# A change to a kernel

A Trainium2 kernel in Tile for eight cores. Each change is traced through the code before it is run; then its result is given, and at the end why.

## The inputs

From the reference program:

~~~python
kernel_name = 'mk_adj_preln_d1_adj_r2_b2a7dd'
_drawn_inputs = setup_float32
def setup_float32(seed: int=0):
    np.random.seed(seed)
    _w = jnp.asarray
    def _rec_inputs():
        import jax
        import jax.numpy as jnp
        _gk = jax.random.key(0)
        x = 7.22e-05 + 1 * jax.random.normal(jax.random.fold_in(_gk, 1), (4096, 512), jnp.float32)
        _a = jax.random.bernoulli(jax.random.fold_in(_gk, 2), 0.00195312, (4096, 4096))
        _a = jnp.logical_or(_a, jnp.swapaxes(_a, -1, -2))
        _a = jnp.logical_or(_a, jnp.eye(4096, dtype=bool))
        _af = _a.astype(jnp.float32)
        adj = _af
        return (x, adj)
    x, adj = _rec_inputs()
    def _L0_gnn_setup():
        import jax, jax.numpy as jnp
        import numpy as np
        N = 4096
        D = 512
        key = jax.random.key(0)
        ks = jax.random.split(key, 13)
        w_scale = 1.0 / np.sqrt(D)
        inp = {'query': jax.random.normal(ks[0], (N, D), dtype=jnp.float32), 'key': jax.random.normal(ks[1], (N, D), dtype=jnp.float32), 'value': jax.random.normal(ks[2], (N, D), dtype=jnp.float32), 'adj_matrix': jax.random.randint(ks[3], (N, N), 0, 2).astype(jnp.float32), 'Wq': jax.random.normal(ks[4], (D, D), dtype=jnp.float32) * w_scale, 'bq': jax.random.normal(ks[5], (D,), dtype=jnp.float32) * 0.01, 'Wk': jax.random.normal(ks[6], (D, D), dtype=jnp.float32) * w_scale, 'bk': jax.random.normal(ks[7], (D,), dtype=jnp.float32) * 0.01, 'Wv': jax.random.normal(ks[8], (D, D), dtype=jnp.float32) * w_scale, 'bv': jax.random.normal(ks[9], (D,), dtype=jnp.float32) * 0.01, 'Wm': jax.random.normal(ks[10], (D, D), dtype=jnp.float32) * w_scale, 'bm': jax.random.normal(ks[11], (D,), dtype=jnp.float32) * 0.01}
        return inp
    _L0_gnn_all = _L0_gnn_setup()
    _L0_gnn_in = {k: v for k, v in _L0_gnn_all.items() if k in ('key', 'value', 'Wq', 'bq', 'Wk', 'bk', 'Wv', 'bv', 'Wm', 'bm')}
    del _L0_gnn_all
    return {'x': x, 'adj': adj, 'L0_gnn_key': _L0_gnn_in['key'], 'L0_gnn_value': _L0_gnn_in['value'], 'L0_gnn_Wq': _L0_gnn_in['Wq'], 'L0_gnn_bq': _L0_gnn_in['bq'], 'L0_gnn_Wk': _L0_gnn_in['Wk'], 'L0_gnn_bk': _L0_gnn_in['bk'], 'L0_gnn_Wv': _L0_gnn_in['Wv'], 'L0_gnn_bv': _L0_gnn_in['bv'], 'L0_gnn_Wm': _L0_gnn_in['Wm'], 'L0_gnn_bm': _L0_gnn_in['bm']}
def setup_float32(seed=0):
    import zlib
    import numpy as np
    out = dict(_drawn_inputs(seed))
    spreads = {}
    factors = {'L0_gnn_bq': 64.0, 'L0_gnn_bk': 64.0, 'L0_gnn_bv': 6.089, 'L0_gnn_bm': 5.69}
    for name, (base, spread) in spreads.items():
        noise = np.random.default_rng([zlib.crc32(name.encode()), seed]).standard_normal(out[name].shape)
        drawn = base * np.exp(spread * noise) if base else spread * noise
        out[name] = jnp.asarray(drawn.astype(out[name].dtype))
    for name, factor in factors.items():
        out[name] = (out[name] * factor).astype(out[name].dtype)
    return out
def setup_inputs():
    return {k: jnp.asarray(v).astype(jnp.bfloat16) for k, v in setup_float32(0).items()}
~~~

## The kernel

This version passes the check below.

~~~python
import concourse.bass as bass
from concourse import mybir
from concourse.masks import make_identity
BF = mybir.dt.bfloat16
F32 = mybir.dt.float32
ACT = mybir.ActivationFunctionType
ALU = mybir.AluOpType
AX = mybir.AxisListType
N, D, P, R = 4096, 512, 128, 8
ROWS = N // R
NT = ROWS // P
DC = D // P
MC = N // P
NEG = -1e9
SCALE = 1.0 / 64.0 / NEG
THR = 1e-5 / 1e9
EPS = 1e-5
def input_shard_spec():
    rows = ("core_a", "core_b", "hbm")
    return {"x": (rows, None), "adj": (rows, None)}
def kernel(tc, ins, outs):
    nc = tc.nc
    x, adj = ins["x"], ins["adj"]
    key, value = ins["L0_gnn_key"], ins["L0_gnn_value"]
    Wq, Wk, Wv, Wm = (ins["L0_gnn_W" + c] for c in "qkvm")
    bq, bk, bv, bm = (ins["L0_gnn_b" + c] for c in "qkvm")
    out = outs[0]
    groups = [list(range(R))]
    with (
        tc.sbuf_pool(name="const", bufs=1) as cp,
        tc.sbuf_pool(name="small", bufs=2) as sp,
        tc.sbuf_pool(name="hp", bufs=4) as hp,
        tc.psum_pool(name="ps_s", bufs=4) as ps_s,
        tc.psum_pool(name="ps_m", bufs=2) as ps_m,
        tc.psum_pool(name="ps_u", bufs=2) as ps_u,
    ):
        xs = cp.tile([P, NT, D], BF, name="xs")
        wq = cp.tile([P, DC, D], BF, name="wq")
        wk = cp.tile([P, DC, D], BF, name="wk")
        wv = cp.tile([P, DC, D], BF, name="wv")
        wmT = cp.tile([P, DC, D], BF, name="wmT")
        keyT = cp.tile([P, DC, N], BF, name="keyT")
        adjs = cp.tile([P, NT, N], BF, name="adjs")
        vals = cp.tile([P, MC, D], BF, name="vals")
        bcol = cp.tile([P, 3, DC], BF, name="bcol")
        bm_row = cp.tile([1, D], BF, name="bm_row")
        tbs = [cp.tile([P, N], F32, name=f"tb{t}") for t in range(NT)]
        order = tc.manual_schedule(
            engines={
                mybir.EngineType.PE, mybir.EngineType.DVE, mybir.EngineType.Activation, mybir.EngineType.SP
            }
        )
        order.__enter__()
        warm = cp.tile([P, D], BF, name="warm")
        nc.vector.memset(warm[:], 0.0)
        brow = cp.tile([3 * DC, P], BF, name="brow")
        for c in range(2):
            sl = slice(2 * c, 2 * c + 2)
            rw = slice(c * 256, c * 256 + 256)
            nc.scalar.dma_start(out=wq[:, sl, :], in_=Wq[rw, :].rearrange("(c p) d -> p c d", p=P))
            nc.sync.dma_start(out=wk[:, sl, :], in_=Wk[rw, :].rearrange("(c p) d -> p c d", p=P))
        nc.gpsimd.dma_start(out=xs[:, 0, :], in_=x[0:P, :])
        nc.gpsimd.dma_start(out=xs[:, 1, :], in_=x[P : 2 * P, :])
        for i, b in enumerate((bq, bk, bv)):
            nc.gpsimd.dma_start(out=brow[i * DC : (i + 1) * DC, :], in_=b.rearrange("(c p) -> c p", p=P))
        nc.gpsimd.dma_start(out=xs[:, 2:, :], in_=x[2 * P :, :].rearrange("(t p) d -> p t d", p=P))
        nc.gpsimd.dma_start(out=bm_row[:], in_=bm[None, :])
        adj_r = adj.rearrange("(t p) m -> p t m", p=P)
        for g in range(8):
            cols = slice(g * 512, (g + 1) * 512)
            nc.sync.dma_start_transpose(out=keyT[:, :, cols], in_=key[cols, :])
            nc.sync.dma_start(out=adjs[:, 0:2, cols], in_=adj_r[:, 0:2, cols])
        def load_adj(t, half):
            cols = slice(half * 2048, half * 2048 + 2048)
            nc.sync.dma_start(out=adjs[:, t, cols], in_=adj_r[:, t, cols])
        val_r = value.rearrange("(c p) d -> p c d", p=P)
        def load_value(g):
            nc.sync.dma_start(out=vals[:, g * 4 : (g + 1) * 4, :], in_=val_r[:, g * 4 : (g + 1) * 4, :])
        load_adj(2, 0)
        load_adj(2, 1)
        load_value(0)
        load_adj(3, 0)
        load_adj(3, 1)
        load_value(1)
        load_value(2)
        ident = cp.tile([P, P], BF, name="ident")
        make_identity(nc, ident[:])
        ones = cp.tile([1, P], BF, name="ones")
        nc.gpsimd.memset(ones[:], 1.0)
        epst = cp.tile([P, 1], F32, name="epst")
        nc.vector.memset(epst[:], EPS)
        hT = cp.tile([P, DC, ROWS], BF, name="hT")
        mv = cp.tile([P, NT, 2], F32, name="mv")
        rstd = cp.tile([P, NT], F32, name="rstd")
        nmr = cp.tile([P, NT], F32, name="nmr")
        def stats(t):
            st = hp.tile([P, 6], F32, name="st")
            nc.vector.bn_stats(out=st[:], in_=xs[:, t, :])
            nc.vector.bn_aggr(out=mv[:, t, :], in_=st[:])
            tt = slice(t, t + 1)
            nc.scalar.activation(out=rstd[:, tt], in_=mv[:, t, 1:2], func=ACT.Sqrt, bias=epst[:], scale=1.0)
        def normalize(t):
            tt = slice(t, t + 1)
            nc.vector.reciprocal(out=rstd[:, tt], in_=rstd[:, tt])
            nc.vector.scalar_tensor_tensor(
                out=nmr[:, tt], in0=mv[:, t, 0:1], scalar=-1.0, in1=rstd[:, tt], op0=ALU.mult, op1=ALU.mult
            )
            h = hp.tile([P, D], BF, name="h")
            nc.scalar.activation(
                out=h[:], in_=xs[:, t, :], func=ACT.Relu, bias=nmr[:, tt], scale=rstd[:, tt]
            )
            return h
        def transpose_h(t, h):
            pt = ps_m.tile([P, DC, P], BF, name="pt", tag="m")
            for c in range(DC):
                nc.tensor.transpose(pt[:, c, :], h[:, c * P : (c + 1) * P], ident[:])
            nc.vector.tensor_copy(out=hT[:, :, t * P : (t + 1) * P], in_=pt[:])
        stats(0)
        stats(1)
        h0 = normalize(0)
        h1 = normalize(1)
        m1 = cp.tile([P, DC, D], BF, name="m1")
        pw = ps_u.tile([P, D], F32, name="pw", tag="pu")
        def keep_warm(n):
            for _ in range(n):
                nc.tensor.matmul(pw[:], warm[:, 0:P], warm[:], start=True, stop=True)
        keep_warm(10)
        pm = [ps_s.tile([P, D], F32, name="ps", tag="ps") for _ in range(DC)]
        def m1_part(c):
            for i in range(DC):
                nc.tensor.matmul(
                    pm[i][:], wq[:, c, i * P : (i + 1) * P], wk[:, c, :], start=c == 0, stop=c == DC - 1
                )
        m1_part(0)
        m1_part(1)
        transpose_h(0, h0)
        m1_part(2)
        m1_part(3)
        nc.vector.tensor_copy(out=m1[:, 0, :], in_=pm[0][:])
        nc.scalar.copy(out=m1[:, 1, :], in_=pm[1][:])
        pbt = ps_m.tile([P, 3 * DC], BF, name="pbt", tag="m")
        nc.tensor.transpose(pbt[:], brow[:], ident[0 : 3 * DC, 0 : 3 * DC])
        nc.vector.tensor_copy(out=bcol[:].rearrange("p a b -> p (a b)"), in_=pbt[:])
        nc.vector.tensor_copy(out=m1[:, 2, :], in_=pm[2][:])
        nc.scalar.copy(out=m1[:, 3, :], in_=pm[3][:])
        transpose_h(1, h1)
        bqwk = cp.tile([P, DC], F32, name="bqwk")
        w1 = cp.tile([P, DC], BF, name="w1")
        pb = ps_m.tile([P, 2, DC], F32, name="pb", tag="m")
        for w, b in ((wk, 0), (wq, 1)):
            for i in range(DC):
                for c in range(DC):
                    nc.tensor.matmul(
                        pb[:, b, i : i + 1], w[:, c, i * P : (i + 1) * P], bcol[:, b, c : c + 1],
                        start=c == 0, stop=c == DC - 1,
                    )
        nc.vector.tensor_scalar(out=bqwk[:], in0=pb[:, 0, :], scalar1=SCALE, scalar2=None, op0=ALU.mult)
        nc.vector.tensor_copy(out=w1[:], in_=pb[:, 1, :])
        keep_warm(4)
        bqb = cp.tile([P, DC, P], BF, name="bqb")
        bvb = cp.tile([P, DC, P], BF, name="bvb")
        nc.gpsimd.tensor_copy(out=bqb[:], in_=bcol[:, 0, :].unsqueeze(2).to_broadcast([P, DC, P]))
        nc.gpsimd.tensor_copy(out=bvb[:], in_=bcol[:, 2, :].unsqueeze(2).to_broadcast([P, DC, P]))
        qT = cp.tile([P, DC, ROWS], BF, name="qT")
        crow = cp.tile([P, NT], F32, name="crow")
        def project_q(t):
            tt = slice(t * P, (t + 1) * P)
            pq = ps_m.tile([P, DC, P], F32, name="pq", tag="m")
            for i in range(DC):
                for c in range(DC):
                    nc.tensor.matmul(
                        pq[:, i, :], m1[:, c, i * P : (i + 1) * P], hT[:, c, tt],
                        start=c == 0, stop=c == DC - 1,
                    )
            nc.vector.scalar_tensor_tensor(
                out=qT[:, :, tt], in0=pq[:], scalar=SCALE,
                in1=bqwk[:].unsqueeze(2).to_broadcast([P, DC, P]), op0=ALU.mult, op1=ALU.add,
            )
            pc = ps_m.tile([P, 1], F32, name="pc", tag="m")
            for c in range(DC):
                nc.tensor.matmul(pc[:], hT[:, c, tt], w1[:, c : c + 1], start=c == 0, stop=False)
            for c in range(DC):
                nc.tensor.matmul(pc[:], bqb[:, c, :], bcol[:, 1, c : c + 1], start=False, stop=c == DC - 1)
            nc.vector.tensor_scalar(
                out=crow[:, t : t + 1], in0=pc[:], scalar1=SCALE, scalar2=None, op0=ALU.mult
            )
        stats(2)
        project_q(0)
        h2 = normalize(2)
        project_q(1)
        sm = cp.tile([P, NT], F32, name="sm")
        rs = cp.tile([P, NT], F32, name="rs")
        mx = cp.tile([P, NT, 4], F32, name="mx")
        MW = 1024
        def scores(t, j):
            cols = slice(j * 512, j * 512 + 512)
            ps = ps_s.tile([P, D], F32, name="ps", tag="ps")
            for c in range(DC):
                nc.tensor.matmul(
                    ps[:], qT[:, c, t * P : (t + 1) * P], keyT[:, c, cols], start=c == 0, stop=c == DC - 1
                )
            nc.vector.scalar_tensor_tensor(
                out=tbs[t][:, cols], in0=ps[:], scalar=crow[:, t : t + 1], in1=adjs[:, t, cols],
                op0=ALU.add, op1=ALU.mult,
            )
            if j % 2:
                cols = slice(j // 2 * MW, (j // 2 + 1) * MW)
                nc.scalar.activation(out=adjs[:, t, cols], in_=tbs[t][:, cols], func=ACT.Abs)
        def mask(t, g):
            cols = slice(g * MW, (g + 1) * MW)
            flag, tb = adjs[:, t, cols], tbs[t][:, cols]
            nc.vector.tensor_scalar(out=flag, in0=flag, scalar1=THR, scalar2=None, op0=ALU.is_lt)
            nc.vector.tensor_tensor_reduce(
                out=tb, in0=flag, in1=tb, op0=ALU.add, op1=ALU.max,
                scale=NEG, scalar=-3e38, accum_out=mx[:, t, g : g + 1],
            )
        pT = [None] * NT
        def softmax(t):
            nm = sp.tile([P, 1], F32, name="nm")
            nc.vector.tensor_reduce(out=nm[:], in_=mx[:, t, :], axis=AX.X, op=ALU.max, negate=True)
            nc.scalar.activation(
                out=adjs[:, t, :], in_=tbs[t][:], func=ACT.Exp, bias=nm[:], scale=1.0, accum_out=sm[:, t : t + 1]
            )
            pT[t] = tbs[t][:].bitcast(BF)[:, 0:N].rearrange("p (c n) -> p c n", n=P)
            nc.sync.dma_start_transpose(out=pT[t], in_=adjs[:, t, :])
        stats(3)
        scores(0, 0)
        scores(1, 0)
        h3 = normalize(3)
        transpose_h(2, h2)
        project_q(2)
        scores(0, 1)
        scores(1, 1)
        transpose_h(3, h3)
        project_q(3)
        for j in range(2, 8):
            scores(0, j)
            scores(1, j)
            if j in (3, 5, 7):
                mask(0, (j - 3) // 2)
        m2 = wq
        xb = tbs[0][:, N // 2 :].rearrange("p (t d) -> p t d", d=D)
        def combine_out():
            for i in range(DC):
                p2 = ps_m.tile([P, D], F32, name="p2", tag="m")
                for c in range(DC):
                    nc.tensor.matmul(
                        p2[:], wv[:, c, i * P : (i + 1) * P], wmT[:, c, :], start=c == 0, stop=c == DC - 1
                    )
                nc.scalar.copy(out=m2[:, i, :], in_=p2[:])
            pbm = ps_m.tile([P, D], F32, name="pbm", tag="m")
            for c in range(DC):
                nc.tensor.matmul(pbm[:], bvb[:, c, :], wmT[:, c, :], start=c == 0, stop=False)
            nc.tensor.matmul(pbm[:], ones[:], bm_row[:], start=False, stop=True)
            for t in range(NT):
                nc.vector.tensor_tensor(out=xb[:, t, :], in0=xs[:, t, :], in1=pbm[:], op=ALU.add)
        pus = [None] * NT
        def pv(t, k):
            if k == 0:
                pus[t] = ps_u.tile([P, D], F32, name="pu", tag="pu")
            for c in range(k * 8, k * 8 + 8):
                nc.tensor.matmul(pus[t][:], pT[t][:, c, :], vals[:, c, :], start=c == 0, stop=c == MC - 1)
        us, uTs = [None] * NT, [None] * NT
        def u_evac(t):
            nc.vector.reciprocal(out=rs[:, t : t + 1], in_=sm[:, t : t + 1])
            us[t] = sp.tile([P, D], BF, name="u")
            nc.vector.tensor_scalar(
                out=us[t][:], in0=pus[t][:], scalar1=rs[:, t : t + 1], scalar2=None, op0=ALU.mult
            )
        def u_transpose(t):
            put = ps_m.tile([P, DC, P], BF, name="put", tag="m")
            for c in range(DC):
                nc.tensor.transpose(put[:, c, :], us[t][:, c * P : (c + 1) * P], ident[:])
            uTs[t] = sp.tile([P, DC, P], BF, name="uT")
            nc.vector.tensor_copy(out=uTs[t][:], in_=put[:])
        dst = out.rearrange("(r t p) f -> t p r f", r=R, t=NT)
        def project_out(t):
            po = ps_m.tile([P, D], F32, name="po", tag="m")
            for c in range(DC):
                nc.tensor.matmul(po[:], uTs[t][:, c, :], m2[:, c, :], start=c == 0, stop=c == DC - 1)
            o = sp.tile([P, D], BF, name="o")
            nc.vector.tensor_tensor(out=o[:], in0=po[:], in1=xb[:, t, :], op=ALU.add)
            every = keyT[:, t, :].rearrange("p (r f) -> p r f", r=R)
            with tc.collective(replica_groups=groups, shared_outs=[every], sems=1) as cc:
                (recv,) = cc.sems
                inc = cc.remote_dma_broadcast_einops(
                    every, o[:], remote_sem=recv, repeat="R p f -> S p R f"
                )
                cc.wait_inc(recv, inc, acquire=[every])
            nc.sync.dma_start(out=dst[t], in_=every)
        scores(2, 0)
        mask(0, 3)
        softmax(0)
        scores(2, 1)
        scores(2, 2)
        scores(2, 3)
        mask(1, 0)
        scores(2, 4)
        scores(2, 5)
        mask(1, 1)
        scores(2, 6)
        scores(2, 7)
        for g in range(3, 6):
            load_value(g)
        scores(3, 0)
        mask(1, 2)
        scores(3, 1)
        scores(3, 2)
        mask(1, 3)
        softmax(1)
        pv(0, 0)
        scores(3, 3)
        scores(3, 4)
        mask(2, 0)
        pv(0, 1)
        scores(3, 5)
        mask(2, 1)
        pv(0, 2)
        scores(3, 6)
        scores(3, 7)
        load_value(6)
        load_value(7)
        nc.sync.dma_start(out=wv[:], in_=Wv.rearrange("(c p) d -> p c d", p=P))
        nc.sync.dma_start_transpose(out=wmT[:], in_=Wm[:, :])
        mask(2, 2)
        mask(2, 3)
        softmax(2)
        pv(1, 0)
        for g in range(4):
            mask(3, g)
        softmax(3)
        pv(0, 3)
        u_evac(0)
        pv(1, 1)
        pv(1, 2)
        u_transpose(0)
        pv(1, 3)
        u_evac(1)
        combine_out()
        u_transpose(1)
        pv(2, 0)
        project_out(0)
        pv(2, 1)
        project_out(1)
        pv(2, 2)
        pv(2, 3)
        u_evac(2)
        pv(3, 0)
        u_transpose(2)
        pv(3, 1)
        project_out(2)
        pv(3, 2)
        pv(3, 3)
        u_evac(3)
        u_transpose(3)
        project_out(3)
        order.__exit__(None, None, None)
~~~

## The check

Each version is built for the chip and then run in the instruction-level simulator with its race detector on. The run must end, and the outputs must be finite and agree with the reference within bounds. A version can fail by a data race, a semaphore race, a deadlock, NaN or inf, wrong values, a read of memory that it has not written, or a refusal by the build. The simulator fills memory that was never written with NaN and refuses most reads of bytes that still belong to an earlier tile. Tile gives a tile its slot at its first write; tiles of one tag take their slots in the order in which the code first writes them, while other ready work may be reordered; a deadlock over slots is found when the kernel is built.

## Change 1, to the kernel above

~~~diff
--- before.py
+++ after.py
@@ -60,9 +60,9 @@
             nc.scalar.dma_start(out=wq[:, sl, :], in_=Wq[rw, :].rearrange("(c p) d -> p c d", p=P))
             nc.sync.dma_start(out=wk[:, sl, :], in_=Wk[rw, :].rearrange("(c p) d -> p c d", p=P))
         nc.gpsimd.dma_start(out=xs[:, 0, :], in_=x[0:P, :])
-        nc.gpsimd.dma_start(out=xs[:, 1, :], in_=x[P : 2 * P, :])
         for i, b in enumerate((bq, bk, bv)):
             nc.gpsimd.dma_start(out=brow[i * DC : (i + 1) * DC, :], in_=b.rearrange("(c p) -> c p", p=P))
+        nc.gpsimd.dma_start(out=xs[:, 1, :], in_=x[P : 2 * P, :])
         nc.gpsimd.dma_start(out=xs[:, 2:, :], in_=x[2 * P :, :].rearrange("(t p) d -> p t d", p=P))
         nc.gpsimd.dma_start(out=bm_row[:], in_=bm[None, :])
         adj_r = adj.rearrange("(t p) m -> p t m", p=P)
@@ -77,12 +77,13 @@
         def load_value(g):
             nc.sync.dma_start(out=vals[:, g * 4 : (g + 1) * 4, :], in_=val_r[:, g * 4 : (g + 1) * 4, :])
         load_adj(2, 0)
+        nc.sync.dma_start(out=wv[:], in_=Wv.rearrange("(c p) d -> p c d", p=P))
+        nc.sync.dma_start_transpose(out=wmT[:], in_=Wm[:, :])
         load_adj(2, 1)
-        load_value(0)
         load_adj(3, 0)
         load_adj(3, 1)
+        load_value(0)
         load_value(1)
-        load_value(2)
         ident = cp.tile([P, P], BF, name="ident")
         make_identity(nc, ident[:])
         ones = cp.tile([1, P], BF, name="ones")
@@ -116,8 +117,8 @@
                 nc.tensor.transpose(pt[:, c, :], h[:, c * P : (c + 1) * P], ident[:])
             nc.vector.tensor_copy(out=hT[:, :, t * P : (t + 1) * P], in_=pt[:])
         stats(0)
+        h0 = normalize(0)
         stats(1)
-        h0 = normalize(0)
         h1 = normalize(1)
         m1 = cp.tile([P, DC, D], BF, name="m1")
         pw = ps_u.tile([P, D], F32, name="pw", tag="pu")
@@ -133,9 +134,9 @@
                 )
         m1_part(0)
         m1_part(1)
-        transpose_h(0, h0)
         m1_part(2)
         m1_part(3)
+        transpose_h(0, h0)
         nc.vector.tensor_copy(out=m1[:, 0, :], in_=pm[0][:])
         nc.scalar.copy(out=m1[:, 1, :], in_=pm[1][:])
         pbt = ps_m.tile([P, 3 * DC], BF, name="pbt", tag="m")
@@ -156,7 +157,6 @@
                     )
         nc.vector.tensor_scalar(out=bqwk[:], in0=pb[:, 0, :], scalar1=SCALE, scalar2=None, op0=ALU.mult)
         nc.vector.tensor_copy(out=w1[:], in_=pb[:, 1, :])
-        keep_warm(4)
         bqb = cp.tile([P, DC, P], BF, name="bqb")
         bvb = cp.tile([P, DC, P], BF, name="bvb")
         nc.gpsimd.tensor_copy(out=bqb[:], in_=bcol[:, 0, :].unsqueeze(2).to_broadcast([P, DC, P]))
@@ -176,7 +176,7 @@
                 out=qT[:, :, tt], in0=pq[:], scalar=SCALE,
                 in1=bqwk[:].unsqueeze(2).to_broadcast([P, DC, P]), op0=ALU.mult, op1=ALU.add,
             )
-            pc = ps_m.tile([P, 1], F32, name="pc", tag="m")
+            pc = ps_u.tile([P, 1], F32, name="pc", tag="pu")
             for c in range(DC):
                 nc.tensor.matmul(pc[:], hT[:, c, tt], w1[:, c : c + 1], start=c == 0, stop=False)
             for c in range(DC):
@@ -223,31 +223,33 @@
             )
             pT[t] = tbs[t][:].bitcast(BF)[:, 0:N].rearrange("p (c n) -> p c n", n=P)
             nc.sync.dma_start_transpose(out=pT[t], in_=adjs[:, t, :])
+        scores(0, 0)
         stats(3)
-        scores(0, 0)
         scores(1, 0)
+        transpose_h(2, h2)
+        scores(0, 1)
         h3 = normalize(3)
-        transpose_h(2, h2)
         project_q(2)
-        scores(0, 1)
         scores(1, 1)
         transpose_h(3, h3)
+        scores(0, 2)
         project_q(3)
-        for j in range(2, 8):
+        scores(1, 2)
+        for j in range(3, 8):
             scores(0, j)
             scores(1, j)
             if j in (3, 5, 7):
                 mask(0, (j - 3) // 2)
         m2 = wq
         xb = tbs[0][:, N // 2 :].rearrange("p (t d) -> p t d", d=D)
-        def combine_out():
-            for i in range(DC):
-                p2 = ps_m.tile([P, D], F32, name="p2", tag="m")
-                for c in range(DC):
-                    nc.tensor.matmul(
-                        p2[:], wv[:, c, i * P : (i + 1) * P], wmT[:, c, :], start=c == 0, stop=c == DC - 1
-                    )
-                nc.scalar.copy(out=m2[:, i, :], in_=p2[:])
+        def combine_out(i):
+            p2 = ps_m.tile([P, D], F32, name="p2", tag="m")
+            for c in range(DC):
+                nc.tensor.matmul(
+                    p2[:], wv[:, c, i * P : (i + 1) * P], wmT[:, c, :], start=c == 0, stop=c == DC - 1
+                )
+            nc.scalar.copy(out=m2[:, i, :], in_=p2[:])
+        def out_bias():
             pbm = ps_m.tile([P, D], F32, name="pbm", tag="m")
             for c in range(DC):
                 nc.tensor.matmul(pbm[:], bvb[:, c, :], wmT[:, c, :], start=c == 0, stop=False)
@@ -291,40 +293,25 @@
         scores(2, 0)
         mask(0, 3)
         softmax(0)
-        scores(2, 1)
-        scores(2, 2)
-        scores(2, 3)
-        mask(1, 0)
-        scores(2, 4)
-        scores(2, 5)
-        mask(1, 1)
-        scores(2, 6)
-        scores(2, 7)
-        for g in range(3, 6):
+        for i in range(DC):
+            if i:
+                scores(2, 2 * i)
+            scores(2, 2 * i + 1)
+            mask(1, i)
+            combine_out(i)
+        for g in range(2, 5):
             load_value(g)
-        scores(3, 0)
-        mask(1, 2)
-        scores(3, 1)
-        scores(3, 2)
-        mask(1, 3)
         softmax(1)
-        pv(0, 0)
-        scores(3, 3)
-        scores(3, 4)
-        mask(2, 0)
-        pv(0, 1)
-        scores(3, 5)
-        mask(2, 1)
-        pv(0, 2)
-        scores(3, 6)
-        scores(3, 7)
-        load_value(6)
-        load_value(7)
-        nc.sync.dma_start(out=wv[:], in_=Wv.rearrange("(c p) d -> p c d", p=P))
-        nc.sync.dma_start_transpose(out=wmT[:], in_=Wm[:, :])
-        mask(2, 2)
-        mask(2, 3)
+        for i in range(DC):
+            scores(3, 2 * i)
+            scores(3, 2 * i + 1)
+            mask(2, i)
+            if i < 3:
+                pv(0, i)
+        for g in range(5, 8):
+            load_value(g)
         softmax(2)
+        out_bias()
         pv(1, 0)
         for g in range(4):
             mask(3, g)
@@ -336,10 +323,9 @@
         u_transpose(0)
         pv(1, 3)
         u_evac(1)
-        combine_out()
-        u_transpose(1)
         pv(2, 0)
         project_out(0)
+        u_transpose(1)
         pv(2, 1)
         project_out(1)
         pv(2, 2)
~~~

### Trace

1. The hunks in order, without judgement.
   - On the gpsimd queue, the load of `xs[:, 1, :]` moves behind the three `brow` loads.
   - On SP, `wv` and `wmT` load between `load_adj(2, 0)` and `load_adj(2, 1)`. `load_value(0)` moves after `load_adj(3, 1)`, and the early `load_value(2)` goes.
   - `h0 = normalize(0)` moves ahead of `stats(1)`.
   - `transpose_h(0, h0)` moves behind `m1_part(3)` (tag `m`).
   - `keep_warm(4)` goes (tile `pw`).
   - `pc` moves from `ps_m` tag `m` to `ps_u` tag `pu`.
   - The first scores, `transpose_h` and `project_q` calls interleave differently, and the loop starts at j = 3.
   - `combine_out` becomes `combine_out(i)`, and the bias part becomes `out_bias()`.
   - The middle section becomes two loops over `DC`, with value groups 2 to 4 loaded between them and 5 to 7 after them.
   - `u_transpose(1)` moves behind `project_out(0)`, and the late `combine_out()` goes.

2. Moved loads of `xs` and `brow`. Both loads are still written above those readers, so Tile gives each reader a dependency on its load. Only the issue order on the gpsimd queue changed.

3. Early `wv` and `wmT`. The first readers are `combine_out(0)`, which takes `wv[:, c, ...]` and `wmT[:, c, :]`, and later `out_bias`. Both loads stand far above them. Could the added `dma_start_transpose` run with a transpose of another stream? Every transposing DMA printed is `nc.sync`, which is one stream. The Trainium skill's page on DMA, "DMA: Bandwidth & Descriptors", names corruption only between different streams. This place holds.

4. `normalize(0)` before `stats(1)`. `normalize(0)` reads `rstd[:, 0:1]` and `mv[:, 0, 0:1]`, which `stats(0)` writes above it. Tags `h` and `st` have four slots and each gets four tiles in all, t = 0 to 3, so no slot is reused there.

5. `transpose_h(0, h0)` after `m1_part(3)`. It takes tag `m` slot 0, and `pbt` takes the other. `pb` then needs the slot of `pt`, freed by the DVE copy into `hT`, which is written straight after the transposes. DVE meets that copy before the `m1[:, 0, :]` copy, and nothing it needs comes later on PE. Closed.

6. Tag `pu` with two slots: can the order of first writes jam? The order is pw, pc0, pc1, pc2, pc3, pu0, pu1, pu2, pu3.
   - pw has only its ten matmuls as accessors, so its slot frees for pc1.
   - Each pc frees at its `crow` operation, which is written right behind its matmuls.
   - pu0 starts at `pv(0, 0)`, after all four `project_q`.
   - pu1 takes the other slot at `pv(1, 0)`.
   - pu2 at `pv(2, 0)` waits for `u_evac(0)`, and pu3 at `pv(3, 0)` waits for `u_evac(1)`. Both evacuations are written earlier.
   
   With the engines in program order, every wait points backwards. No cycle is found. A [128, 1] fp32 tile pads to one bank, so the bank total is unchanged at 4 + 2 + 2 = 8.

7. Scores and masks, counted.
   - Row tiles 0 and 1: j = 0, 1, 2 are written one by one, then 3 to 7 in the loop. `if j in (3, 5, 7)` gives masks 0, 1 and 2 of tile 0, and `mask(0, 3)` follows. The Abs at j = 3 covers columns 1024 to 2047, with j = 2 already written.
   - Tile 2: j = 0 before the loop, then i = 0 gives 1, i = 1 gives 2 and 3, and i = 3 gives 6 and 7.
   - `mask(1, 0..3)` precedes `softmax(1)`.
   - Tile 3: i = 0 gives 0 and 1, and i = 3 gives 6 and 7. `mask(2, 0..3)` precedes `softmax(2)`.
   
   `project_q(2)` and `project_q(3)` precede their scores. All columns are covered.

8. `combine_out(i)` writes `m2[:, i, :]`, which is `wq`. Are there later readers of the old `wq`? The readers are `m1_part` and the `pb` loop with `(wq, 1)`, both above. `project_q` reads `m1`. i runs 0 to 3, so all of `m2` exists before `project_out(0)`. Nothing is lost here.

9. `out_bias` writes `xb`, which is fp32 columns 2048 to 4095 of `tbs[0]`. The Exp of `softmax(0)` reads those columns earlier in the text. `pT[0]` is the bf16 view of elements 0 to 4095, that is bytes 0 to 8191, while `xb` starts at byte 8192. The two are disjoint.

10. Value groups against their readers. `load_value(g)` writes chunks 4g to 4g + 3 of `vals`. `pv(t, k)` reads `vals[:, c, :]` for `c in range(k * 8, k * 8 + 8)`. Does each group stand before its reader?
    - Written before the second loop: groups 0 and 1 early, then `for g in range(2, 5)`, so chunks 0 to 19.
    - i = 0: `pv(0, 0)` reads chunks 0 to 7, groups 0 and 1. Present.
    - i = 1: `pv(0, 1)` reads 8 to 15, groups 2 and 3. Present.
    - i = 2: `pv(0, 2)` reads 16 to 23, groups 4 and 5. Group 4 gives 16 to 19. Chunks 20 to 23 belong to group 5, and `for g in range(5, 8)` stands after the loop.
    
    In the version before, `for g in range(3, 6)` stood ahead of `pv(0, 0)`, so group 5 was in place.

11. Could the load still arrive in time? Tile derives dependencies from the order of the text. `pv(0, 2)` comes first, so its read of chunks 20 to 23 has no producer, and `load_value(5)` becomes a write after that read and waits for it. The load cannot overtake on any schedule. `vals` is a `bufs=1` constant tile, and no other line writes those chunks. The four matmuls c = 20 to 23 therefore stream bytes never written, which hold NaN, into `pus[0]`. If that read were let through, the NaN would spread through `u`, `po` and the output.

12. The tail. `u_transpose(1)` after `project_out(0)` still precedes `project_out(1)`. Tags `u` and `uT` have two slots. `u_evac(2)` needs `u_transpose(0)`, and uT2 needs `project_out(0)`. Both are earlier. `pv(1, 2)` and the later calls find groups 5 to 7 loaded.

13. Weighing. One fault remains and it is certain on every schedule: `pv(0, 2)` reads `vals` chunks 20 to 23 before `load_value(5)`. It is met first as a read of unwritten memory, and NaN would only be its consequence. The forecast is a failure at that read.

Verdict before the run: it reads memory that it has not written, or goes out of bounds (chance of passing: 3 in 100).

### Result

The version read memory that it had not written, or went out of bounds.

~~~text
concourse.bass_interp.WorkerFailure: Worker process crashed during simulation: 1 (exit code 1), 2 (exit code 1), 3 (exit code 1), 4 (exit code 1), 5 (exit code 1), 6 (exit code 1), 7 (exit code 1), 8 (exit code 1)
Worker 1 raised RuntimeError: Attempt to read data for sbuf tensor vals_119 (id: 13) accessed memory that's uninitialized
(The other workers' errors are in this exception's `raised`, and on stderr.)
~~~

## Trying a fix

Step 10 found this fault. The message's `vals_119` is the tile `vals`: `pv(0, 2)` reads chunks 20 to 23 before `load_value(5)`, which the change put behind the loop with `for g in range(5, 8)`. Group 5 has to load ahead of the second loop.

~~~diff
--- before.py
+++ after.py
@@ -300,5 +300,5 @@
             mask(1, i)
             combine_out(i)
-        for g in range(2, 5):
+        for g in range(2, 6):
             load_value(g)
         softmax(1)
@@ -309,5 +309,5 @@
             if i < 3:
                 pv(0, i)
-        for g in range(5, 8):
+        for g in range(6, 8):
             load_value(g)
         softmax(2)
~~~

Groups 0 to 5 now supply chunks 0 to 23 before `pv(0, 0)` to `pv(0, 2)`; groups 6 and 7 still precede `pv(1, 3)` and `pv(0, 3)`. Each group loads once, and no tile or byte is added. The moved load waits for nothing later on SP. The crash could have hidden a fault in the reordered tail, but tags `m` and `pu` and the reuse of `wq` and `keyT` show only backward waits, so passing is likely. Chance of passing: 93 in 100.

The patched version passed the check.

The pass confirms that loading group 5 ahead of `pv(0, 2)` removes the refused read; the patched version was not run on a chip. The patch cures the fault and keeps the change's other moves, giving up only the late place of `load_value(5)`. "Group 5 has to load ahead of the second loop" is too strict: any place above `pv(0, 2)` satisfies the rule. Neither hunk was tested alone, and the printed code shows no other place to mend.

## Why change 1 failed

Tile takes dependencies from the order of the text: a read has no producer to wait for in a load written below it, and that load becomes a write that waits for the read. In the original kernel `for g in range(3, 6)` before `pv(0, 0)` gave the protection.

A chip would likely be harmed too, though this was not run there: the matmuls would accumulate whatever SBUF held, and row tile 0 would be wrong.

The trace in hindsight. The forecast was right. Step 10 decided it by counting chunks per group, and step 11 closed the escape that the load might arrive in time. Step 5 slips on one wait: `transpose_h(1, h1)` stands between `pbt` and `pb`, so its tile takes the slot of the first `pt`, and `pb` takes the slot of `pbt`, freed by the copy into `bcol`. Both releases are written earlier, so the step's conclusion stands. The result settles that the read itself is refused, before the NaN of step 11 can reach an output. The patched version keeps the moves of steps 2 to 9 and 12 and passes, so in the simulator they raise nothing. No step rested on left-out lines.

To carry over. When loads of one buffer are split into groups and moved around a loop that consumes them, list for each trip the chunks read and the groups loaded above it in the text, since Tile gives a read no wait on a load written after it.
